# A change to a kernel

A Trainium2 kernel in raw Bass. Each change is traced through the code before it is run; then its result is given, and at the end why.

## The inputs

From the reference program:

~~~python
kernel_name = 'mk_perceiver_d1_seqx_r4_9be328'
~~~

The reference program's inputs, by name, type and shape:

~~~text
x: float32 [16, 64, 256]
ctx_1024: float32 [16, 1601, 256]
L0_xattn_Wq: float32 [256, 256]
L0_xattn_bq: float32 [256]
L0_xattn_Wk: float32 [256, 256]
L0_xattn_bk: float32 [256]
L0_xattn_Wv: float32 [256, 256]
L0_xattn_bv: float32 [256]
L0_xattn_Wo: float32 [256, 256]
L0_xattn_bo: float32 [256]
L0_attn_Wqkv: float32 [256, 768]
L0_attn_bqkv: float32 [768]
L0_attn_Wout: float32 [256, 256]
L0_attn_bout: float32 [256]
L0_ffn_wg: float32 [256, 8]
L0_ffn_W: float32 [8, 256, 256]
L0_ffn_b: float32 [8, 256]
~~~

## The kernel

This version passes the check below. Parts that the changes do not touch are left out, as marked.

~~~python
import numpy as np
import concourse.bass as bass
from concourse import mybir
from contextlib import ExitStack
P = 128
D = 256
KT = D // P
HEADS = 16
DH = D // HEADS
B = 16
SQ = 64
SK = 1601
NCH = -(-SK // P)
SKP = SK + SK % 2
LAST = SK - (NCH - 1) * P
HP = HEADS // 2
TILES = B * SQ // P
E = 8
# ... lines 19 to 23 left out
NSB = 2
# ... lines 25 to 34 left out
NPIECE = -(-SK // 512)
# ... lines 36 to 38 left out
FULL = SK // 512
# ... lines 40 to 49 left out
KV_AT = {(b, u): KV_BASE[b] + n for b in range(B) for n, u in enumerate(kv_order(b))}
# ... lines 51 to 56 left out
HIGH_AT = {x: n for n, x in enumerate(HIGHS)}
# ... lines 58 to 108 left out
def max_unit(m):
# ... lines 110 to 112 left out
    rest = SK - FULL * 512
# ... lines 114 to 125 left out
GPS_COUNT = {unit: n + 1 for n, unit in enumerate(GPS_LOW)}
DVE_COUNT = {unit: n + 1 for n, unit in enumerate(DVE_LOW)}
SPLIT = 801
def piece(n):
    return n * 512, min(512, SK - n * 512)
# ... lines 131 to 136 left out
def low_quarters(u):
    n0, nn = piece(u % NPIECE) if u < KUNITS else (2 * (u - KUNITS) * P, min(2 * P, SK - 2 * (u - KUNITS) * P))
    return 2 if n0 + nn <= SPLIT else 4
def build(nc, x, ctxT, wqT, wkT, wvT, bqk, woT, wqkv, wout, brows, wg, weT, be, consts, ones2, out):
# ... lines 141 to 143 left out
    with ctx:
        def sb(name, shape, dt=f32):
            return ctx.enter_context(nc.sbuf_tensor(name, shape, dt))
        def sem(name):
            return ctx.enter_context(nc.semaphore(name))
# ... lines 149 to 153 left out
        ones_bf, tri_bf = sb("ones_bf", [P, P], bf16), sb("tri_bf", [P, P], bf16)
# ... lines 155 to 157 left out
        cbuf = [sb(f"cbuf{p}", [P, KT, SK]) for p in range(2)]
        clow = [sb(f"clow{p}", [P, KT, SKP], bf16) for p in range(2)]
        khigh = sb("khigh", [P, KT, SKP], bf16)
        klow = sb("klow", [P, KT, SKP], bf16)
        kstack = [sb(f"kstack{p}", [P, HP, SKP], bf16) for p in range(2)]
# ... lines 163 to 205 left out
        rooms = [flat3(kstack[0]).bitcast(f32), vstack[0][:, :, :, :].rearrange("p c h n -> p (c h n)").bitcast(f32)]
        rooms += [flat3(a).bitcast(f32) for a in (khigh, klow)]
# ... lines 208 to 217 left out
        f_T = [carve(D, keys_rooms) for _ in lanes]
        f_x, f_rows = [carve(D, keys_rooms) for _ in lanes], [carve(D, keys_rooms) for _ in lanes]
        f_high, f_low = ([carve(D // 2, keys_rooms) for _ in lanes] for _ in range(2))
        dense = range(TILES - BY_SLOT)
        b_high, b_low = ([carve(D // 2) for _ in dense] for _ in range(2))
        sc, kbd_flat = ([carve(4 * D) for _ in lanes] for _ in range(2))
        vbd = [carve(2 * HP * 2 * (DH + 1)).rearrange("p (b h j d) -> p b h j d", b=2, h=HP, j=2) for _ in fronts]
        sqT = [carve(D) for _ in lanes]
        a2, res, h2 = ([carve(D) for _ in lanes] for _ in range(3))
        y = [carve(D) for _ in dense]
        late_rooms = [flat3(kstack[1]).bitcast(f32), vstack[1][:, :, :, :].rearrange("p c h n -> p (c h n)").bitcast(f32)]
# ... lines 229 to 235 left out
        b_T = [carve_late(D) for _ in lanes]
# ... lines 237 to 248 left out
        group_of = lambda t: next(g for g, (a, b) in enumerate(GROUPS) if a <= t < b)
        x2_kept = [carve_late(D) for _ in range(BY_SLOT)] + [carve_late(D, 4) for _ in dense]
        back = [kbd_flat[2][:, n * D:(n + 1) * D] for n in range(4)] + [sc[2][:, 1, n * D:(n + 1) * D] for n in range(2)]
        slot_rows = [carve_late(2 * D, 1) for _ in range(E // 2)]
        s_high, s_low = ([carve_late(D, 1).bitcast(bf16).rearrange("p (n c) -> p n c", c=P) for _ in lanes] for _ in range(2))
# ... lines 254 to 258 left out
        def lane_tiles(name, shape):
            return [sb(f"{name}_{n}", shape) for n in lanes]
# ... lines 261 to 265 left out
        lg, ex, eq, keep, spare_row = (carve_late(TILES * E, 3).rearrange("p (t e) -> p t e", e=E) for _ in range(5))
# ... lines 267 to 270 left out
        kept, total, spare, weight, lmax, lsum, first, gate = (carve_late(TILES, 3) for _ in range(8))
# ... lines 272 to 275 left out
        ps_score = ctx.enter_context(nc.psum_tensor("ps_score", [P, NSB, 512], f32))
        ps_out = ctx.enter_context(nc.psum_tensor("ps_out", [P, 2, 512], f32))
        f_bank = [[pair[:, n, :] for n in range(2)] for pair in (ps_kv, ps_front, ps_score)]
        b_bank = [[ps_out[:, n, r * D:(r + 1) * D] for r in range(2)] for n in lanes]
        ld_ones, ld_ones2, qbd_hi_rdy, q_rdy = (sem(n) for n in ("ld_ones", "ld_ones2", "qbd_hi_rdy", "q_rdy"))
        ld_x, ld_x2, ld_c, ld_wk, ld_wv, ld_wq, ld_b, ld_t, ld_o, ld_row, ld_e = (
            sem("ld_" + n) for n in ("x", "x2", "c", "wk", "wv", "wq", "b", "t", "o", "row", "e"))
        ones_set, st0_rdy, mv0_rdy, var0_rdy, rs0_rdy, bq4_rdy = (
            sem(n) for n in ("ones_set", "st0_rdy", "mv0_rdy", "var0_rdy", "rs0_rdy", "bq4_rdy"))
        fills_set = sem("fills_set")
        h0_rdy, q_sent, w_rdy, c_first, kv_free_act, v0_rdy, v0_low = (
            sem(n) for n in ("h0_rdy", "q_sent", "w_rdy", "c_first", "kv_free_act", "v0_rdy", "v0_low"))
        c_loaded = [sem("c_loaded0"), sem("c_loaded1")]
        q_loaded = sem("q_loaded")
        k_stacked = [sem(f"k_stacked{hp}") for hp in range(HP)]
        clow_done = sem("clow_done")
        wk_high, clow_dve = sem("wk_high"), sem("clow_dve")
        kv_done, kv_free, high_done = sem("kv_done"), sem("kv_free"), sem("high_done")
        m_done, m_free = sem("m_done"), sem("m_free")
        max_done, shift_ready, shift_done, shift_copied = (
            sem(n) for n in ("max_done", "shift_ready", "shift_done", "shift_copied"))
        score_done, exp_done, pv_done = sem("score_done"), sem("exp_done"), sem("pv_done")
        plow_dve, plow_gps = sem("plow_dve"), sem("plow_gps")
        out_inverse, out_read, att_done = sem("out_inverse"), sem("out_read"), sem("att_done")
        ev = {n: sem("t_" + n) for n in (
            "bvrow", "c_ps", "crow", "xb", "attT_ps", "attT", "o_ps", "x1", "stats1", "agg1", "var1", "rs1", "res",
            "h1", "h1T_ps", "h1H", "h1L", "qk_ps", "v_ps", "v", "rot", "rT_ps", "qT", "kbd", "s_ps", "smax", "sub", "exp",
            "pT_ps", "pT", "pv_ps", "srec", "att2", "att2T_ps", "att2T", "w_ps", "x2", "stats2", "agg2", "var2", "rs2",
            "h2", "h2T_ps", "h2T", "h2H", "h2L", "lg_ps", "lg", "lmax", "lsub", "ranked", "first", "mask", "lsum", "ex",
            "gate", "loc_ps", "keep", "wgt", "e_ps", "y", "slot_part", "slot", "spot",
            "sT_ps", "sH", "sL", "s_ps2", "sy", "back")}
        out_sent = sem("t_out")
        zeros_set, zeros_sent, y_sent = (sem("t_" + n) for n in ("zeros", "zeros_sent", "y_sent"))
        scattered = [sem(f"t_scattered{n}") for n in lanes]
        x_loaded = [sem(f"t_x_loaded{n}") for n in range(E // 2)]
        gathered = [sem(f"t_gathered{n}") for n in range(BY_SLOT)]
        mask_rdy = sem("t_mask4")
        ld_be, picked_rdy, pick_rdy, bias_rdy, wrot_rdy, we_rdy, vbd_set = (
            sem("t_" + n) for n in ("ld_be", "picked", "pick", "bias", "wrot", "we", "vbd"))
        locations = lambda a, b: b_bank[(b - 1) % LANES][1][:, 0:(b - a) * E].rearrange("p (t e) -> p t e", e=E)
        block = ctx.enter_context(nc.Block())
        def high(a):
            return a.bitcast(bf16)[:, 1::2]
        def kv_bank(b, u):
            return (ps_kv, ps_out)[KV_BANK[b, u] // 2][:, KV_BANK[b, u] % 2, :]
        def wait_free(eng, units):
            for frees, done in ((False, kv_free), (True, kv_free_act)):
                wait(eng, done, max((FREE_AT[x] for x in units if act_frees(*x) == frees), default=0))
        def bank_users(b, u):
            return [x for x, n in KV_AT.items() if n == KV_BEFORE[b, u]]
        def v0_stage(u):
            return prob[(u - KUNITS) // 2][:, (u - KUNITS) % 2 * 512:(u - KUNITS) % 2 * 512 + 512]
        def query_unit(t, u):
            return (0, u) if t == 0 else (2 * (t - 1), u + 2)
        def query_tile(b, u):
            return b // 2 + (u - NREAL) // 2
        def c_high(par, k, n0, n):
            return cbuf[par][:, k, :].bitcast(bf16)[:, 2 * n0 + 1:2 * (n0 + n):2]
        def p_high(slot, c0, n):
            return prob[slot][:, :].bitcast(bf16)[:, 2 * c0 + 1:2 * (c0 + n):2]
        @block.sync
        def _(sp):
            for n0, n1 in ((0, SPLIT), (SPLIT, SK)):
                sp.dma_start(cbuf[0][:, :, n0:n1], ctxT[0].rearrange("(k p) n -> p k n", p=P)[:, :, n0:n1])\
                    .then_inc(c_loaded[0] if n0 else c_first, 16)
                if n0 == 0:
                    sp.dma_start(w_f[0][:, :, :], wkT.rearrange("(k p) n -> p k n", p=P)).then_inc(ld_wk, 16)
                else:
                    sp.dma_start(w_f[1][:, :, :], wvT.rearrange("(k p) n -> p k n", p=P)).then_inc(ld_wv, 16)
            sp.dma_start(x_all[:, D:TILES * D].rearrange("p (t d) -> p t d", t=TILES - 1),
                         x.rearrange("(t p) d -> p t d", p=P)[:, 1:TILES, :]).then_inc(ld_x2, 16)
            sp.dma_start(cbuf[1][:, :, :], ctxT[1].rearrange("(k p) n -> p k n", p=P)).then_inc(c_loaded[1], 16)
            sp.dma_start(kstack[0][96:98, :, :].rearrange("p a n -> p (a n)").bitcast(f32), ones2).then_inc(ld_ones, 16)
            sp.dma_start(kstack[1][96:98, :, :].rearrange("p a n -> p (a n)").bitcast(f32), ones2).then_inc(ld_ones2, 16)
            def send_queries(t):
                wait_free(sp, [query_unit(t, NREAL + 1)])
                for n in range(2):
                    sp.dma_start(q_dram[n, 2 * t:2 * t + 2].rearrange("b p n -> p b n"),
                                 qbd[n][:, :, :].rearrange("p (b o) c -> p b (o c)", o=KT)).then_inc(q_sent, 16)
            def keys(b):
                par = b % 2
                wait(sp, score_done, 2 * NCH * (b - 1))
                sp.wait_ge(q_sent, 32 * (b // 2 + 1))
                for g, n in enumerate((0, 0, 1)):
                    sp.dma_start(qstack[par][32 * g:32 * g + 32, :, :].rearrange("p (r o) c -> p r (o c)", o=KT),
                                 q_dram[n, b].rearrange("(r p) n -> p r n", p=32)).then_inc(q_loaded, 16)
                for t in range(KT):
                    wait_free(sp, [(b, u) for u in range(NPIECE * t, NPIECE * (t + 1))])
                    for r in range(4):
                        for g, src in enumerate((khigh, klow, khigh)):
                            sp.dma_start(kstack[par][32 * g:32 * g + 32, 4 * t + r, 0:SK],
                                         src[32 * r:32 * r + 32, t, 0:SK]).then_inc(k_stacked[4 * t + r], 16)
                if b % 2 == 0 and b < B - 2:
                    send_queries(b // 2 + 1)
                if b + 2 < B:
                    wait(sp, kv_done, KV_BASE[b + 1])
                    sp.dma_start(cbuf[par][:, :, :], ctxT[b + 2].rearrange("(k p) n -> p k n", p=P))\
                        .then_inc(c_loaded[par], 16)
            send_queries(0)
            for b in BATCHES:
                keys(b)
                if 1 <= b <= E + BY_SLOT:
                    sp.wait_ge(zeros_set, 1)
                    empty = slot_x[(b - 1) * P:b * P, :] if b <= E else slot_y[SLOTS + (b - 1 - E) * P:SLOTS + (b - E) * P, :]
                    sp.dma_start(empty, zeros).then_inc(zeros_sent, 16)
                if b == B - 2:
                    sp.wait_ge(kv_done, KV_BASE[B - 1])
                    sp.dma_start(wo_sb, woT.rearrange("(k p) n -> p k n", p=P)).then_inc(ld_o, 16)
                    sp.dma_start(wout_sb, wout.rearrange("(k p) n -> p k n", p=P)).then_inc(ld_o, 16)
                    sp.dma_start(brow[:, 0, :], brows[D:2 * D].partition_broadcast(P)).then_inc(ld_row, 16)
                    sp.dma_start(brow[:, 1, :], brows[5 * D:6 * D].partition_broadcast(P)).then_inc(ld_row, 16)
            sp.wait_ge(kv_done, KV_BASE[B])
            for k in range(KT):
                sp.dma_start(we_sb[k].rearrange("p (e n) -> p e n", e=E),
                             weT.rearrange("e (k p) n -> k p e n", p=P)[k]).then_inc(ld_e, 16)
            for n in lanes:
                sp.wait_ge(scattered[n], 16 * len(range(n, BY_SLOT, LANES)))
            for p in range(E // 2):
                sp.dma_start(slot_rows[p].rearrange("p (e d) -> p e d", e=2),
                             slot_x[pair_rows(p), :].rearrange("(e p) d -> p e d", p=P))\
                    .then_inc(x_loaded[p], 16)
            for p in range(E // 2):
                sp.wait_ge(ev["sy"], p + 1)
                sp.dma_start(slot_y[pair_rows(p), :].rearrange("(e p) d -> p e d", p=P),
                             slot_rows[p].rearrange("p (e d) -> p e d", e=2)).then_inc(y_sent, 16)
            for t in range(BY_SLOT):
                sp.wait_ge(ev["back"], t + 1)
                sp.dma_start(out[t * P:t * P + P, :], back[t]).then_inc(out_sent, 16)
            for t in range(BY_SLOT, TILES):
                sp.wait_ge(ev["y"], E * (t - BY_SLOT + 1))
                sp.dma_start(out[t * P:t * P + P, :], y[t - BY_SLOT]).then_inc(out_sent, 16)
            sp.wait_ge(out_sent, 16 * TILES)
        @block.gpsimd
        def _(pool):
            nc.gpsimd.memset(ones_bf[:, :], 1.0).then_inc(ones_set, 1)
            nc.gpsimd.memset(bias3[:, :], 0.0).then_inc(ones_set, 1)
            nc.gpsimd.memset(half_neg[:, :], -0.5).then_inc(ones_set, 1)
            nc.gpsimd.memset(zeros, 0.0).then_inc(zeros_set, 1)
            pool.wait_ge(ones_set, 3)
            def query_norm(t):
                pool.wait_ge(var0_rdy, t + 1)
                nc.gpsimd.tensor_tensor(rs0[:, :], ve0[:, :], half_neg[:, 0:1], ALU.pow).then_inc(rs0_rdy, 1)
                pool.wait_ge(rs0_rdy, t + 1)
                if t:
                    pool.wait_ge(kv_done, KV_AT[query_unit(t - 1, NREAL)] + 1)
                nc.gpsimd.tensor_scalar(h0[:, :], x_all[:, t * D:(t + 1) * D], mv0[:, 0:1], rs0[:, :],
                                        ALU.subtract, ALU.mult).then_inc(h0_rdy, 1)
            query_norm(0)
            def low_context(b, quarter):
                par, k, (a, n) = b % 2, quarter % 2, ((0, SPLIT), (SPLIT, SK - SPLIT))[quarter // 2]
                if quarter == 0 and b >= 2:
                    pool.wait_ge(kv_done, KV_BASE[b - 1])
                if b == 0 and quarter < 2:
                    pool.wait_ge(c_first, 16)
                else:
                    pool.wait_ge(c_loaded[par], 16 * (b // 2 + 1))
                nc.gpsimd.tensor_tensor(clow[par][:, k, a:a + n], cbuf[par][:, k, a:a + n], c_high(par, k, a, n),
                                        ALU.subtract).then_inc(clow_done, 1)
            for quarter in range(3):
                low_context(0, quarter)
            for r in range(3):
                pool.dma_start(bias3[32 * r:32 * r + E, 2 * D:3 * D], be).then_inc(ld_be, 16)
                pool.dma_start(bias3[32 * r:32 * r + 1, 0:2 * D],
                               brows[2 * D:4 * D].rearrange("(p n) -> p n", p=1)).then_inc(ld_be, 16)
            pool.dma_start(bvcol[:, 0, :], brows[0:D].rearrange("(k p) -> p k", p=P),
                           allow_slow_non_contiguous=True).then_inc(ld_be, 16)
            pool.dma_start(bvcol[:, 1, :], brows[4 * D:5 * D].rearrange("(k p) -> p k", p=P),
                           allow_slow_non_contiguous=True).then_inc(ld_be, 16)
            pool.dma_start(wqkv_sb[:, :, :], wqkv.rearrange("(k p) n -> p k n", p=P)).then_inc(ld_t, 16)
            pool.dma_start(wg_sb[:, :, :], wg.rearrange("(k p) n -> p k n", p=P)).then_inc(ld_t, 16)
            def rotated(dst, src):
                nc.gpsimd.tensor_tensor(dst[..., 0:8], src[..., 0:8], src[..., 1:DH:2], ALU.subtract).then_inc(wrot_rdy, 1)
                nc.gpsimd.tensor_tensor(dst[..., 8:DH], src[..., 8:DH], src[..., 0:DH:2], ALU.add).then_inc(wrot_rdy, 1)
            def fold(n, contexts_done, values_done, chunks_done, norms_done):
                pool.wait_ge(clow_done, contexts_done)
# ... lines 451 to 477 left out
            def low_prob(b, k):
                _, n = keys_of(k)
# ... lines 480 to 495 left out
            def rooms_empty():
                pool.wait_ge(score_done, 2 * NCH * (B - 1))
                pool.wait_ge(pv_done, NCH * (B - 1))
                for hp in range(HP):
                    pool.wait_ge(k_stacked[hp], 48 * B)
# ... lines 501 to 506 left out
                        pool.wait_ge(vbd_set, FRONTS + 2 * n + j + 1)
            def first_constant(t):
                pool.wait_ge(ev["crow"], 1)
                x_rows = x_all[:, t * D:(t + 1) * D]
                nc.gpsimd.tensor_tensor(x_rows, x_rows, crow[:, 0, :], ALU.add).then_inc(ev["xb"], 1)
            def second_constant(t):
                n = t % FRONTS
                pool.wait_ge(ev["crow"], 2)
                pool.wait_ge(ev["x1"], t + 1)
                if t == 0:
                    pool.wait_ge(score_done, 2 * NCH * (B - 1))
                    pool.wait_ge(pv_done, NCH * (B - 1))
                wait(pool, ev["x2"], t + 1 - FRONTS)
                nc.gpsimd.tensor_tensor(res[n], f_x[n], crow[:, 1, :], ALU.add).then_inc(ev["res"], 1)
            def inverse_root(t, a):
                n = lane(t, a)
                pool.wait_ge(ev["var" + a], t + 1)
                nc.gpsimd.tensor_tensor(rs[a][n][:, :], ve[a][n][:, :], half_neg[:, 0:1], ALU.pow).then_inc(ev["rs" + a], 1)
            def low_rows(t):
                n = t % LANES
                pool.wait_ge(ev["h2T"], t + 1)
                pool.wait_ge(ev["h2H"], t - BY_SLOT + 1)
                d = t - BY_SLOT
                nc.gpsimd.tensor_tensor(flat3(b_low[d]), flat3(b_T[n]), flat3(b_high[d]), ALU.subtract).then_inc(ev["h2L"], 1)
            def rows_to_slots(t):
                if t == 0:
                    pool.wait_ge(zeros_sent, 16 * (E + BY_SLOT))
                pool.wait_ge(ev["h2"], t + 1)
                pool.wait_ge(ev["slot"], group_of(t) + 1)
                pool.indirect_dma_start(slot_x, bass.IndirectOffsetOnAxis(ap=slot[:, t:t + 1], axis=0), h2_kept[t], None)\
                    .then_inc(scattered[t % LANES], 16)
            def rows_back(t):
                if t == 0:
                    pool.wait_ge(zeros_sent, 16 * (E + BY_SLOT))
                    pool.wait_ge(y_sent, 16 * (E // 2))
                pool.indirect_dma_start(back[t], None, slot_y, bass.IndirectOffsetOnAxis(ap=slot[:, t:t + 1], axis=0))\
                    .then_inc(gathered[t], 16)
            def low_experts(quarter):
                k, a = quarter // 2, quarter % 2 * 4 * D
                pool.wait_ge(ld_e, 32)
                w = we_sb[k][:, a:a + 4 * D]
                nc.gpsimd.tensor_tensor(we_low[k][:, a:a + 4 * D], w, high(w), ALU.subtract).then_inc(we_rdy, 1)
            contexts = iter([(b, quarter) for b in BATCHES[1:] for quarter in range(4)])
            chunks, folds, roots = iter(GPS_LOW), iter(range(3 + KT)), iter(range(1, TILES))
            contexts_done, values_done, chunks_done, norms_done, values = 3, 0, 0, 1, iter(range(KUNITS, NREAL))
            tiles = {kind: iter(range(TILES)) for kind in "btrRI"}
            tiles.update(Y=iter(range(BY_SLOT, TILES)), s=iter(range(BY_SLOT)), g=iter(range(BY_SLOT)))
            for letter in program(POOL_PROGRAM):
                if letter == "c":
                    low_context(*next(contexts))
                    contexts_done += 1
                if letter == "f":
                    fold(next(folds), contexts_done, values_done, chunks_done, norms_done)
                if letter == "v":
                    first_values_low(next(values))
                    values_done += 1
                if letter == "q":
                    query_norm(next(roots))
                    norms_done += 1
                if letter == "p":
                    chunks_done += 1
                if letter == "p":
                    low_prob(*next(chunks))
                if letter == "Z":
                    rooms_empty()
                if letter == "b":
                    first_constant(next(tiles["b"]))
                if letter == "t":
                    second_constant(next(tiles["t"]))
                if letter == "r":
                    inverse_root(next(tiles["r"]), "1")
                if letter == "R":
                    inverse_root(next(tiles["R"]), "2")
                if letter == "Y":
                    low_rows(next(tiles["Y"]))
                if letter == "I":
                    low_experts(next(tiles["I"]))
                if letter == "s":
                    rows_to_slots(next(tiles["s"]))
                if letter == "g":
                    rows_back(next(tiles["g"]))
        @block.tensor
        def _(pe):
            def norm_columns0(b, u):
                t = query_tile(b, u)
                pe.wait_ge(h0_rdy, t + 1)
                if t == 0:
                    pe.wait_ge(ld_c, 16)
                wait_free(pe, bank_users(b, u))
                for k in range(KT):
                    mm = nc.tensor.transpose(kv_bank(b, u)[:, k * P:(k + 1) * P], h0[:, k * P:(k + 1) * P], ident)
                mm.then_inc(kv_done, 1)
            def query(b, u):
                if query_tile(b, u) == 0:
                    pe.wait_ge(ld_wq, 16)
                wait_free(pe, [(b, u - 1)] + bank_users(b, u))
                for o in range(KT):
                    for k in range(KT):
                        mm = nc.tensor.matmul(kv_bank(b, u)[:, 0:2 * KT * SQ]
                                              .rearrange("p (b o q) -> p b o q", b=2, o=KT)[:, :, o, :],
                                              wq_sb[:, k, o * P:(o + 1) * P],
                                              h0T[:, k, :].rearrange("p (b q) -> p b q", b=2),
                                              start=(k == 0), stop=(k == KT - 1), skip_group_check=True)
                mm.then_inc(kv_done, 1)
            def project(b, u):
                par = b % 2
                if b == 0:
                    pe.wait_ge(c_first, 16)
                if b or low_quarters(u) == 4:
                    pe.wait_ge(c_loaded[par], 16 * (b // 2 + 1))
                if low_quarters(u) == 2:
                    pe.wait_ge(clow_done, 4 * b - (b > 0) + 2)
                else:
                    pe.wait_ge(clow_done, 4 * b + 3)
                    pe.wait_ge(clow_dve, 1)
                if b == 0:
                    pe.wait_ge(w_rdy, 1 if u < KUNITS else 3)
                wait_free(pe, bank_users(b, u))
                ps = kv_bank(b, u)
                if u < KUNITS:
                    t, n = divmod(u, NPIECE)
                    n0, nn = piece(n)
                    terms = [(w, c, k) for k in range(KT) for w, c in ((w_hi, 0), (w_hi, 1), (w_lo, 0))]
                    for j, (w, c, k) in enumerate(terms):
                        rhs = clow[par][:, k, n0:n0 + nn] if c else c_high(par, k, n0, nn)
                        mm = nc.tensor.matmul(ps[:, 0:nn], w[0][:, k, t * P:(t + 1) * P], rhs,
                                              start=(j == 0), stop=(j == len(terms) - 1))
                else:
                    c0 = 2 * (u - KUNITS)
                    for a, c in enumerate(range(c0, min(c0 + 2, NCH))):
                        n0, nn = keys_of(c)
                        terms = [(w, hi, k) for k in range(KT) for w, hi in ((w_hi, 1), (w_lo, 1), (w_hi, 0))]
                        for j, (w, hi, k) in enumerate(terms):
                            lhs = c_high(par, k, n0, nn) if hi else clow[par][:, k, n0:n0 + nn]
                            mm = nc.tensor.matmul(ps[0:nn, a * D:(a + 1) * D], lhs, w[1][:, k, :],
                                                  start=(j == 0), stop=(j == len(terms) - 1))
                mm.then_inc(kv_done, 1)
            def bank_free(b, pos):
                b, pos = (b, pos - 2) if pos >= 2 else (b - 1, pos - 2 + NM)
                if pos in SHIFT_POS:
                    wait(pe, shift_copied, 2 * b + SHIFT_POS.index(pos) + 1)
                else:
                    wait(pe, m_free, MUNITS * b + pos - (pos > SHIFT_POS[0]) + 1)
            def max_scores(b, m):
                par = b % 2
                ps = ps_front[:, front_pos(m) % 2, :]
                bank_free(b, front_pos(m))
                if m == 0:
                    pe.wait_ge(q_loaded, 48 * (b + 1))
                for at, hp, n in max_unit(m):
                    n0, nn = piece(n)
                    if n == 0:
                        pe.wait_ge(k_stacked[hp], 48 * (b + 1))
                    mm = nc.tensor.matmul(ps[:, at:at + nn], qstack[par][0:96, q_at(hp), :],
                                          kstack[par][0:96, hp, n0:n0 + nn], start=True, stop=True)
                mm.then_inc(m_done, 1)
            def shift_rows(b, half):
                pe.wait_ge(shift_ready, 2 * b + half + 1)
                bank_free(b, SHIFT_POS[half])
                for j in range(4):
                    mm = nc.tensor.matmul(ps_front[0:98, SHIFT_POS[half] % 2, j * P:(j + 1) * P],
                                          mparts[4 * half + j], ident_bf[:, :], start=True, stop=True)
                mm.then_inc(shift_done, 1)
            def score_half(b, h):
                k, e = divmod(h, 2)
                n0, nn = keys_of(k)
                par = b % 2
                wait(pe, exp_done, 2 * NCH * b + h - NSB + 1)
                if k == 0:
                    pe.wait_ge(shift_copied, 2 * b + e + 1)
                if h == 0 and b == 0:
                    pe.wait_ge(fills_set, 3)
                    pe.wait_ge(ld_ones, 16)
                if h == 0 and b == 1:
                    pe.wait_ge(ld_ones2, 16)
                for j in range(4):
                    hp = 4 * e + j
                    mm = nc.tensor.matmul(ps_score[0:nn, h % NSB, j * P:(j + 1) * P],
                                          kstack[par][0:98, hp, n0:n0 + nn], qstack[par][0:98, q_at(hp), :],
                                          start=True, stop=True)
                mm.then_inc(score_done, 1)
            def weigh(b, k, half):
                par = b % 2
# ... lines 690 to 701 left out
                for part in range(2):
                    for hp in range(4 * half, 4 * half + 4):
                        o = ps_out[:, half, (hp % 4) * OW:(hp % 4 + 1) * OW]
                        lhs = plow[slot][0:nn, hp * P:(hp + 1) * P] if part else p_high(slot, hp * P, P)[0:nn]
                        mm = nc.tensor.matmul(o[:, 32 * part:OW], lhs, vstack[par][0:nn, k, hp, 32 * part:OW],
# ... lines 707 to 711 left out
            def transposes(dst, src, done):
                for j in range(src.shape[1] // P):
                    mm = nc.tensor.transpose(dst[:, j * P:(j + 1) * P], src[:, j * P:(j + 1) * P], ident)
# ... lines 715 to 719 left out
            def product3(dst, rows_high, rows_low, w_high, w_low, biases=()):
                terms = [(rows, w, k) for k in range(KT)
                         for rows, w in ((rows_high, w_high), (rows_high, w_low), (rows_low, w_high))]
                for i, (rows, w, k) in enumerate(terms):
                    mm = nc.tensor.matmul(dst, rows[:, k, :], w(k), start=(i == 0), stop=(i == len(terms) - 1 and not biases),
                                          skip_group_check=True)
                for i, (cols, row, bias) in enumerate(biases):
# ... lines 727 to 729 left out
            def constants():
# ... lines 731 to 734 left out
                for a, w in enumerate((wo_sb, wout_sb)):
# ... lines 736 to 804 left out
            def self_columns(t):
# ... lines 806 to 810 left out
                for g, (a, b) in enumerate(GROUPS):
# ... lines 812 to 830 left out
            def counts(g):
                a, b = GROUPS[g]
                pe.wait_ge(ones_set, 3)
                pe.wait_ge(ev["mask"], g + 1)
                nc.tensor.matmul(locations(a, b), tri_bf[:, :], mask[:, a:b, :], start=True, stop=(b == 1), skip_group_check=True)
                for t in range(a, b):
                    for s in range(t):
                        mm = nc.tensor.matmul(locations(a, b)[:, t - a, :], ones_bf[:, :], mask[:, s, :], start=False,
# ... lines 839 to 881 left out
            columns, products = iter(range(E // 2)), iter(range(E // 2))
            for letter in program(PE_PROGRAM):
                if letter == "x":
                    slot_columns(next(columns))
                if letter == "g":
                    slot_experts(next(products))
# ... lines 888 to 938 left out
        def _(act):
# ... lines 940 to 965 left out
            def high_part(b, u):
                par = b % 2
# ... lines 968 to 970 left out
                if u < KUNITS:
                    t, n = divmod(u, NPIECE)
                    n0, nn = piece(n)
                    if n == 0:
                        for r in range(4):
                            wait(act, k_stacked[4 * t + r], 48 * b)
                    nc.scalar.activation(khigh[:, t, n0:n0 + nn], kv_bank(b, u)[:, 0:nn], ACT.Identity,
                                         bias=bcol[:, 1, t:t + 1]).then_inc(high_done, 1)
                else:
# ... lines 980 to 984 left out
                    nc.scalar.copy(vstack[par][0:rows, c0:c0 + nch, :, 32:64],
                                   kv_bank(b, u)[0:rows, 0:nch * D].rearrange("p (c h d) -> p c h d", c=nch, h=HP))\
                        .then_inc(high_done, 1)
            def exponentials(b, h):
                k, e = divmod(h, 2)
                _, nn = keys_of(k)
# ... lines 991 to 997 left out
                nc.scalar.activation(prob[slot][0:nn, e * 512:e * 512 + 512], ps_score[0:nn, h % NSB, :], ACT.Exp)\
# ... lines 999 to 1004 left out
            def rooms_empty():
                for hp in range(HP):
                    act.wait_ge(k_stacked[hp], 48 * B)
# ... lines 1008 to 1064 left out
            exps, copies = (iter([(t, r) for t in range(TILES) for r in range(2)]) for _ in range(2))
# ... lines 1066 to 1118 left out
        def _(dve):
# ... lines 1120 to 1146 left out
            nc.vector.tensor_tensor(clow[0][:, 1, SPLIT:SK], cbuf[0][:, 1, SPLIT:SK], c_high(0, 1, SPLIT, SK - SPLIT),
# ... lines 1148 to 1188 left out
            def low_prob(b, k):
                _, nn = keys_of(k)
# ... lines 1191 to 1196 left out
            def low_part(b, u):
                par = b % 2
                dve.wait_ge(high_done, HIGH_AT[b, u] + 1)
                if u < KUNITS:
                    t, n = divmod(u, NPIECE)
                    n0, nn = piece(n)
                    if n == 0:
                        for r in range(4):
                            wait(dve, k_stacked[4 * t + r], 48 * b)
                    nc.vector.scalar_tensor_tensor(klow[:, t, n0:n0 + nn], kv_bank(b, u)[:, 0:nn], bcol[:, 1, t:t + 1],
                                                   khigh[:, t, n0:n0 + nn], ALU.add, ALU.subtract).then_inc(kv_free, 1)
                else:
# ... lines 1209 to 1211 left out
                    v = vstack[par][0:rows, c0:c0 + nch, :, :]
# ... lines 1213 to 1215 left out
            def maximum(b, m):
# ... lines 1217 to 1219 left out
                _, hp, n = unit[0]
                _, nn = piece(n)
# ... lines 1222 to 1398 left out
            tops, parts = (iter([(t, r) for t in range(TILES) for r in range(2)]) for _ in range(2))
# ... lines 1400 to 1515 left out
~~~

## The check

Each version is built for the chip and then run in the instruction-level simulator with its race detector on. The run must end, and the outputs must be finite and agree with the reference within bounds. A version can fail by a data race, a semaphore race, a deadlock, NaN or inf, wrong values, a read of memory that it has not written, or a refusal by the build. The simulator fills memory that was never written with NaN and refuses most reads of bytes that still belong to an earlier tile. The race detector takes semaphore waits and drains, with what follows from them, as order. Queue order serves between TensorE's matmuls and transposes, except in the row-tile case below; on another engine it does not order a compute instruction's write after an earlier compute instruction's read, whatever the distance. It also counts as data races, when nothing orders them, two engines on one PSUM bank and 32-partition quadrant, reads included; two matmuls from different row tiles of one tiling mode into one bank and quadrant; and two Pool instructions in which different Q7 cores both read or both write the same 16 partitions, the cores being counted from each operand's start partition. A wait on an engine's compute instruction covers its earlier compute instructions. Most reads of SBUF or PSUM bytes last written under another tensor's name are refused, padding included.

## Change 1, to the kernel above

~~~diff
--- before.py
+++ after.py
@@ -361,10 +361,9 @@
                                  q_dram[n, b].rearrange("(r p) n -> p r n", p=32)).then_inc(q_loaded, 16)
                 for t in range(KT):
                     wait_free(sp, [(b, u) for u in range(NPIECE * t, NPIECE * (t + 1))])
-                    for r in range(4):
-                        for g, src in enumerate((khigh, klow, khigh)):
-                            sp.dma_start(kstack[par][32 * g:32 * g + 32, 4 * t + r, 0:SK],
-                                         src[32 * r:32 * r + 32, t, 0:SK]).then_inc(k_stacked[4 * t + r], 16)
+                    for g, src in enumerate((khigh, klow, khigh)):
+                        sp.dma_start(kstack[par][32 * g:32 * g + 32, 4 * t:4 * t + 4, 0:SK],
+                                     src[:, t, 0:SK].rearrange("(r p) n -> p r n", p=32)).then_inc(k_stacked[4 * t], 16)
                 if b % 2 == 0 and b < B - 2:
                     send_queries(b // 2 + 1)
                 if b + 2 < B:
~~~

### Trace

1. There is one hunk, in `keys(b)` on the sync queue.
   - Twelve DMAs per `t`, each 32 partitions by one `kstack` row, become three. Each covers `kstack[par][32g:32g+32, 4t:4t+4, 0:SK]` from `src[:, t, 0:SK].rearrange("(r p) n -> p r n", p=32)`.
   - The increment moves from `k_stacked[4 * t + r]` to `k_stacked[4 * t]`.
   - Touched: `khigh`, `klow` (reads), `kstack` (write), and the eight semaphores `k_stacked[0..7]`.

2. Constants: D=256, so KT=2; HEADS=16, so HP=8; B=16. In the old code, for each batch, `k_stacked[4t+r]` received three increments of 16, that is 48, for each of r=0..3 and t=0,1. All eight semaphores therefore rose by 48 a batch, which is the amount every printed wait counts in.

3. New counts.
   - Batch 0, t=0: three DMAs raise `k_stacked[0]` to 48. t=1: three raise `k_stacked[4]` to 48.
   - Batch 7: both reach 384. Batch 15: both reach 768 = 48 * 16.
   - Indices 1, 2, 3, 5, 6 and 7 stay at 0. Does another printed line raise them? The printed `then_inc` calls on `k_stacked` are in `keys` alone; its creation is `k_stacked = [sem(f"k_stacked{hp}") for hp in range(HP)]`. The left-out ranges cannot be read, but they are identical in the passing version, where 48 per batch came fully from the removed line.

4. Who waits on the silent six?
   - TensorE, `max_scores`: `if n == 0: pe.wait_ge(k_stacked[hp], 48 * (b + 1))`. In batch 0 the first piece of head pair 1 needs `k_stacked[1] >= 48`, and it is 0. The body of `max_unit` is partly left out, so the exact unit is not shown.
   - ScalarE, `high_part`: for u with n == 0, `for r in range(4): wait(act, k_stacked[4 * t + r], 48 * b)`. In batch 0 this asks for 0. In batch 1 at t=0 it asks `k_stacked[1]`, `[2]`, `[3]` for 48, and they are 0.
   - VectorE, `low_part`: the same loop and the same result in batch 1.
   - Pool and ScalarE `rooms_empty`: `for hp in range(HP): pool.wait_ge(k_stacked[hp], 48 * B)`, with `act.wait_ge` alike. These want 768 on all eight, whatever `max_unit` holds.
   So engines block with no increment left to come. The sync queue also stalls later, since its `wait(sp, score_done, 2 * NCH * (b - 1))` and `wait_free` need PE and ScalarE progress. This is a certain stop.

5. Does the source pattern stop the run earlier?
   - `khigh` is `[P, KT, SKP]`, with SKP = 1602 and a row of 3204 bf16 elements. Splitting partitions as `(r p) n -> p r n` gives dim 0 step 3204, count 32; then step 32 * 3204 = 102528, count 4; then 1, count 1601.
   - The second dim steps whole partitions. The Trainium skill says, in its DMA page, that an SBUF-side pattern whose non-leading dim steps whole partitions builds and runs but mis-addresses on the chip, since the partition comes from dim 0 only.
   - On that reading r=1 lies 205056 bytes further along the same partition and r=2 410112 bytes, past the 224 KiB of a partition.
   - Whether the builder or simulator refuses this pattern, follows the chip or uses flat indexing is not shown. By the skill the build itself goes through; under flat indexing the data would be right and the run would go on to step 4.

6. Destination shape: 32 partitions by 4 rows by 1601, matching the source's 32 by 4 by 1601. Rows 4t..4t+3 of partitions 32g..32g+31 are the same bytes as before, so rows 96:98 holding `ones2` are untouched. Descriptors: 128 short rows of 3202 bytes per DMA, far below 65,535 per engine.

7. Ordering of the moved transfers: `wait_free(sp, ...)` still stands before them, over all pieces of `t`, and `wait(sp, score_done, 2 * NCH * (b - 1))` still guards reuse of `kstack[par]`. No wait was removed, so no new race is seen there. Does a consumer read early on `k_stacked[0]`? Three DMAs of 16 must all land for 48, so that threshold covers all four rows.

8. Weighing: the six semaphores that never move block TensorE in batch 0, on every schedule. The source's partition step is a second fault, which could show as a refusal or an out-of-bounds read if the tools check it; that is less certain. The forecast is a hang on `k_stacked[1]`.

Verdict before the run: it deadlocks (chance of passing: 2 in 100).

### Result

The version was refused by the build.

~~~text
AssertionError: Cannot rearrange SBTensorHandle or PSumTensorHandle across different partitions
  line 1512, in kernel: build(nc, *args)
  line 336, in build: @block.sync
  line 375, in _: keys(b)
  line 366, in keys: src[:, t, 0:SK].rearrange("(r p) n -> p r n", p=32)).then_inc(k_stacked[4 * t], 16)
~~~

## Trying a fix

Step 5 found this fault: line 366 regroups the 128 partitions of `khigh` or `klow`, which the build refuses. Step 4's silent semaphores lie behind it. A DRAM relay permits the regrouping, as `q_dram` does; one shared semaphore per `t` serves all four rows.

~~~diff
--- before.py
+++ after.py
@@ -288,5 +288,7 @@
         c_loaded = [sem("c_loaded0"), sem("c_loaded1")]
         q_loaded = sem("q_loaded")
-        k_stacked = [sem(f"k_stacked{hp}") for hp in range(HP)]
+        k_stacked = [s for s in [sem(f"k_stacked{t}") for t in range(KT)] for _ in range(HP // KT)]
+        k_sent = sem("k_sent")
+        k_dram = nc.dram_tensor("k_dram", [KT, 2, P, SK], bf16, kind="Internal")
         clow_done = sem("clow_done")
         wk_high, clow_dve = sem("wk_high"), sem("clow_dve")
@@ -362,7 +364,10 @@
                 for t in range(KT):
                     wait_free(sp, [(b, u) for u in range(NPIECE * t, NPIECE * (t + 1))])
-                    for g, src in enumerate((khigh, klow, khigh)):
+                    for n, src in enumerate((khigh, klow)):
+                        sp.dma_start(k_dram[t, n], src[:, t, 0:SK]).then_inc(k_sent, 16)
+                    sp.wait_ge(k_sent, 32 * (KT * b + t + 1))
+                    for g, n in enumerate((0, 1, 0)):
                         sp.dma_start(kstack[par][32 * g:32 * g + 32, 4 * t:4 * t + 4, 0:SK],
-                                     src[:, t, 0:SK].rearrange("(r p) n -> p r n", p=32)).then_inc(k_stacked[4 * t], 16)
+                                     k_dram[t, n].rearrange("(r p) n -> p r n", p=32)).then_inc(k_stacked[4 * t], 16)
                 if b % 2 == 0 and b < B - 2:
                     send_queries(b // 2 + 1)
~~~

Only DRAM is regrouped now. Three loads still give 48 per `t` and batch, and all four indices name that semaphore, so every wait keeps its count. `k_sent` orders stores before loads; before `k_dram[t]` is rewritten, `wait_free` covers units whose `high_part` and `low_part` waited for the earlier loads. The risks are the new tensor's declaration and a left-out line that depends on eight distinct semaphores; both look small. Chance of passing: 84 in 100.

The patched version passed the check.

The pass confirms that the source can be regrouped in DRAM and that 48 per `t` and batch on a shared semaphore serves the waiters; it was not run on a chip. The patch cures the refusal. It keeps three merged loads, but adds two stores and a `k_sent` wait per `t` and batch on the sync queue, and gives up the direct SBUF-to-SBUF copy. The argument that `wait_free` guards the rewrite of `k_dram[t]` rests in part on `FREE_AT`, whose definition is left out. The relay and the shared semaphores were not tested apart.

## Why change 1 failed

The rule that decides the case is the builder's own, as the message puts it: `rearrange` may not regroup the partition axis of an `SBTensorHandle` or `PSumTensorHandle`. It fits what the Trainium skill's pages on SBUF and DMA state, that partitions come from dim 0 alone. Before the change each DMA took a plain slice, `src[32 * r:32 * r + 32, t, 0:SK]`.

The second fault has its own rule: each semaphore that is waited on has to be raised to the count asked.

On a chip. The build refuses this version, so no program exists and nothing reaches a chip.

The trace in hindsight. Step 5 saw the right operand and the chip's rule for it, but did not find the refusal, although the section on the fix credits it with that: it concluded "by the skill the build itself goes through". Step 8 called the refusal "less certain" than the hang, and its forecast and the verdict named a deadlock where the build refused. How a built pattern behaves on the chip does not settle what this builder's `rearrange` accepts. The printed code hinted otherwise: its other calls on SBUF tensors, such as `"p a n -> p (a n)"` and `"p (b o) c -> p b (o c)"`, keep p alone as the first axis, while splits such as `"(k p) n -> p k n"` and `"(r p) n -> p r n"` are applied to DRAM tensors. A refusal also comes before anything that needs a run.

The semaphore count in steps 2 to 4 stands on the printed lines. That hang was not run, since the build stopped first; the patched version avoids it by letting the four indices of each `t` name one semaphore.

To carry over. When several SBUF DMAs are merged into one, check that no `rearrange` on the SBUF side regroups the partition axis, since this builder refuses it. Check too that every semaphore the separate DMAs raised is still raised to the counts its waiters use.
